# A change to a kernel

A Trainium2 kernel in raw Bass. Each change is traced through the code before it is run; then its result is given, and at the end why.

## The inputs

From the reference program:

~~~python
kernel_name = 'mk_conv_seq_d2_conv_nchw512_r2_3fd8e4'
~~~

The reference program's inputs, by name, type and shape:

~~~text
x: float32 [2, 256, 48, 48]
L0_conv_Wq: float32 [256, 256]
L0_conv_bq: float32 [256]
L0_conv_Wk: float32 [256, 256]
L0_conv_bk: float32 [256]
L0_conv_Wv: float32 [256, 256]
L0_conv_bv: float32 [256]
L0_conv_Wo: float32 [256, 256]
L0_conv_bo: float32 [256]
L0_conv_W1: float32 [1024, 256]
L0_conv_b1: float32 [1024]
L0_conv_g1: float32 [1024]
L0_conv_be1: float32 [1024]
L0_conv_W2: float32 [256, 1024]
L0_conv_b2: float32 [256]
L0_conv_g2: float32 [256]
L0_conv_be2: float32 [256]
L1_conv_g: float32 [1, 256, 1, 1]
L1_conv_w_qkv: float32 [768, 256]
L1_conv_w_out: float32 [256, 256]
L1_conv_b_out: float32 [256]
~~~

## The kernel

This version passes the check below. Parts that the changes do not touch are left out, as marked.

~~~python
from contextlib import ExitStack
import numpy as np
import concourse.bass as bass
from concourse import mybir
F32 = mybir.dt.float32
F32R = mybir.dt.float32r
I32 = mybir.dt.int32
ALU = mybir.AluOpType
ACT = mybir.ActivationFunctionType
AX = mybir.AxisListType
P = 128
B, C, N = 2, 256, 48 * 48
KC = C // P
HEADS, D = 8, 32
# ... lines 15 to 18 left out
SCALE = float(D) ** -0.5
BANK = 512
PAIR = 2 * P
PAIRS = N // PAIR
MCH = N // P
PRE = 6
PCOLS = N // PRE
PM = PCOLS // P
# ... lines 27 to 36 left out
TGROUPS = [(m, min(4, MCH - m)) for m in range(0, MCH, 4)]
NTG = len(TGROUPS)
def cols(start, n):
    return slice(start, start + n) if isinstance(start, int) else bass.ds(start, n)
class Tally:
    semaphore = None
def wait_alone(engine, semaphore, value):
    engine.wait_ge(semaphore, value)
    engine.sem_inc(Tally.semaphore, 1)
def constants(nc, ctx):
    sb = lambda name, shape, dt=F32: ctx.enter_context(nc.sbuf_tensor(name, shape, dt))
    k = {
        "ident": sb("ident", [P, P]),
        "ones": sb("ones", [P, P]),
        "ones_r": sb("ones_r", [P, P], F32R),
        "add_up": sb("add_up", [P, D]),
# ... lines 53 to 56 left out
    Tally.semaphore = ctx.enter_context(nc.semaphore("waits_alone"))
    with nc.Block() as block:
        @block.gpsimd
        def _(pool):
            pool.memset(k["ident"][:, :], 0.0).then_inc(made, 1)
            pool.wait_ge(made, 1)
            pool.affine_select(out=k["ident"][:, :], in_=k["ident"][:, :], compare_op=ALU.not_equal,
                               fill=1.0, base=0, pattern=[[-1, P]],
                               channel_multiplier=1).then_inc(made, 1)
# ... lines 66 to 76 left out
                dve.tensor_copy(k["add_up"][rows, :], k["ident"][rows, rows])
# ... lines 78 to 89 left out
        self.plain, self.preparing, self.before = plain, preparing, before
        self.head = PRE * preparing + (PAIRS - PRE) * plain
# ... lines 92 to 99 left out
class Shared:
    def __init__(self, nc, ctx, cst, xs, name, ahead, uses, q_use):
        sb = lambda n, shape, dt=F32: ctx.enter_context(nc.sbuf_tensor(name + n, shape, dt))
        sem = lambda n: ctx.enter_context(nc.semaphore(name + n))
        self.cst, self.xs, self.uses, self.q_use = cst, xs, uses, q_use
        self.ahead = ahead
        self.wq_s, self.wk_s, self.wv_s = sb("wq", [P, KC, 4 * D]), sb("wk", [P, KC, 4 * D]), sb("wv", [P, KC, D])
        self.bq_s, self.bk_s, self.bv_s = sb("bq", [P, HEADS + 1]), sb("bk", [P, HEADS + 1]), sb("bv", [D, HEADS + 1])
        self.k_raw, self.k_part = sb("k_raw", [P, PCOLS]), sb("k_part", [P, PCOLS], F32R)
        self.q_raw, self.q_part = sb("q_raw", [P, PAIR]), sb("q_part", [P, PAIR], F32R)
        self.k_stack = [sb(f"k_stack{n}", [P, N], F32R) for n in range(2)]
        self.q_stack = [sb(f"q_stack{n}", [P, PAIR], F32R) for n in range(2)]
        self.v_cols = sb("v_cols", [D, PCOLS])
        self.o_head = [sb(f"o_head{n}", [D, N]) for n in range(2)]
        self.bank = ctx.enter_context(nc.psum_tensor(name + "bank", [P, BANK], F32))
        self.x_loaded, self.bias_loaded = sem("x_loaded"), sem("bias_loaded")
        self.wq_loaded, self.wkv_loaded = sem("wq_loaded"), sem("wkv_loaded")
        self.buffers_set = sem("buffers_set")
        self.bank_filled, self.bank_kept = sem("bank_filled"), sem("bank_kept")
        self.k_stack_ready, self.q_stack_ready = sem("k_stack_ready"), sem("q_stack_ready")
        self.o_ready, self.o_stored = sem("o_ready"), sem("o_stored")
# ... lines 121 to 137 left out
        def per_head(h, h_next):
            sync.wait_ge(self.bank_filled, self.uses(h * B, PRE))
            load_projections(sync, (self.wk_s, self.wv_s), (w_k, w_v), h_next, self.wkv_loaded)
            store(h, 0)
            sync.wait_ge(self.bank_filled, self.uses(h * B + 1, PAIRS - self.ahead - 1) + self.q_use + 1)
            load_projections(sync, (self.wq_s,), (w_q,), h_next, self.wq_loaded)
            store(h, 1)
# ... lines 145 to 148 left out
    def bank_free(self, pe, use):
        if not (isinstance(use, int) and use == 0):
            wait_alone(pe, self.bank_kept, use)
    def project(self, pe, use, out, weights, b, col, n):
        self.bank_free(pe, use)
        for kc in range(KC):
# ... lines 155 to 157 left out
    def project_q(self, pe, use, b, i):
        self.project(pe, use, self.bank[:, 0:PAIR], self.wq_s, b, i * PAIR, PAIR)
    def project_k(self, pe, use, b, c):
        self.project(pe, use, self.bank[:, 0:PCOLS], self.wk_s, b, c * PCOLS, PCOLS)
    def project_v(self, pe, use, b, c):
        self.project(pe, use, self.bank[0:D, 0:PCOLS], self.wv_s, b, c * PCOLS, PCOLS)
    def turn_v(self, pe, use):
        self.bank_free(pe, use)
        for m in range(PM):
            last = pe.transpose(self.bank[:, D * m:D * m + D], self.v_cols[:, P * m:P * m + P],
                                self.cst["ident"][0:D, 0:D])
        last.then_inc(self.bank_filled, 1)
# ... lines 170 to 172 left out
    def keep_q(self, act, use, h, pairs_before):
        if not (isinstance(pairs_before, int) and pairs_before == 0):
            act.wait_ge(self.q_stack_ready, pairs_before)
        self.keep(act, use, self.q_raw[:, :], P, PAIR, self.bq_s[:, cols(h, 1)])
    def keep_k(self, act, use, h, chunks_before):
        if not (isinstance(chunks_before, int) and chunks_before == 0):
            act.wait_ge(self.k_stack_ready, chunks_before)
        self.keep(act, use, self.k_raw[:, :], P, PCOLS, self.bk_s[:, cols(h, 1)])
    def keep_v(self, act, use, h):
        self.keep(act, use, self.v_cols[:, :], D, PCOLS, self.bv_s[:, cols(h, 1)])
# ... lines 183 to 186 left out
    def split_k(self, pool, use, b, c, order):
        wait_alone(pool, self.bank_kept, use + 1)
        self.split(pool, self.k_raw[:, :], self.cst["k_low"], self.k_part[:, :],
                   self.k_stack[b][:, cols(c * PCOLS, PCOLS)], order, self.k_stack_ready)
    def split_q(self, pool, use, parity, order):
        wait_alone(pool, self.bank_kept, use + 1)
        self.split(pool, self.q_raw[:, :], self.cst["q_low"], self.q_part[:, :],
                   self.q_stack[parity][:, :], order, self.q_stack_ready)
def attention_top(nc, cst, xs, x, w_q, w_k, w_v, b_q, b_k, b_v, ao):
    ctx = ExitStack()
    with ctx:
        sb = lambda name, shape, dt=F32: ctx.enter_context(nc.sbuf_tensor("a_" + name, shape, dt))
        sem = lambda name: ctx.enter_context(nc.semaphore("a_" + name))
        uses = BankUses(plain=3, preparing=4, before=PRE + 3)
        sh = Shared(nc, ctx, cst, xs, "a_", 3, uses, 0)
        v_s = [sb(f"v{n}", [P, MCH, D]) for n in range(2)]
# ... lines 203 to 213 left out
        minus_max = [sb(f"minus_max{n}", [P, 2]) for n in range(2)]
        above = sb("above", [P, 2])
        sums, one_by_sum = sb("sums", [P, 2]), sb("one_by_sum", [P, 2])
        diagonal = [sb(f"diagonal{n}", [P, P]) for n in range(2)]
        parts = sb("parts", [P, PAIR])
        ps_s = ctx.enter_context(nc.psum_tensor("a_ps_s", [P, 5 * BANK], F32))
        ps_t = [ctx.enter_context(nc.psum_tensor(f"a_ps_t{n}", [P, BANK], F32)) for n in range(2)]
        scores_done, scores_kept = sem("scores_done"), sem("scores_kept")
        kth_ready = sem("kth_ready")
        penalty_ready, masked_ready, probs_ready = sem("penalty_ready"), sem("masked_ready"), sem("probs_ready")
        turned, turned_kept = sem("turned"), sem("turned_kept")
        diagonal_ready = sem("diagonal_ready")
        v_projected, v_cols_kept, v_turned, v_kept = (sem("v_projected"), sem("v_cols_kept"), sem("v_turned"),
                                                      sem("v_kept"))
        tops_taken, dve_order = sem("tops_taken"), sem("dve_order")
        block = ctx.enter_context(nc.Block())
        @block.sync
        def _(sync):
            for b in range(B):
                for kc in range(KC):
                    sync.dma_start(xs[:, kc, b, :], x[b, kc * P:kc * P + P, :]).then_inc(sh.x_loaded, 16)
            sh.load_first(sync, w_q, w_k, w_v, (b_q, b_k, b_v))
            sh.load_and_store(sync, w_q, w_k, w_v, ao,
                              lambda head: sync.wait_ge(sh.bank_kept, uses(head, PAIRS)))
        @block.tensor
        def _(pe):
            def score(tile, u, parity, b, first=False):
                if not first:
                    pe.wait_ge(scores_kept, tile)
                for c, n in SCOLS:
                    last = pe.matmul(ps_s[:, c:c + n], sh.q_stack[parity][:, P * u:P * u + P],
                                     sh.k_stack[b][:, c:c + n], start=True, stop=True)
                last.then_inc(scores_done, 1)
# ... lines 247 to 262 left out
            def project_v(b, c):
                for kc in range(KC):
                    last = pe.matmul(ps_t[0][0:D, 0:PCOLS], sh.wv_s[:, kc, :], xs[:, kc, b, cols(c * PCOLS, PCOLS)],
                                     start=kc == 0, stop=kc == KC - 1)
                last.then_inc(v_projected, 1)
            def turn_v(n):
                wait_alone(pe, v_cols_kept, n + 1)
                for m in range(PM):
                    last = pe.transpose(ps_t[1][:, D * m:D * m + D], sh.v_cols[:, P * m:P * m + P],
                                        cst["ident"][0:D, 0:D])
                last.then_inc(v_turned, 1)
# ... lines 274 to 339 left out
            def keep_v(b, c, n):
                wait_alone(act, v_turned, n + 1)
                act.activation(v_s[b][:, cols(c * PM, PM), :],
                               ps_t[1][:, 0:PM * D].rearrange("p (m d) -> p m d", d=D),
                               ACT.Copy).then_inc(v_kept, 1)
# ... lines 345 to 356 left out
            def exponentials(tile, u, parity):
                act.wait_ge(masked_ready, tile + 1)
                act.activation(probs[u][:, :], probs[u][:, :], ACT.Exp, scale=SCALE,
                               bias=minus_max[parity][:, u:u + 1], accum_out=sums[:, u:u + 1]
                               ).then_inc(probs_ready, 1)
# ... lines 362 to 428 left out
        def _(dve):
# ... lines 430 to 444 left out
            def diagonals(u):
                dve.tensor_scalar(diagonal[u][:, :], cst["ident"][:, :], one_by_sum[:, u:u + 1], None,
                                  ALU.mult).then_inc(diagonal_ready, 1)
# ... lines 448 to 493 left out
            def hand_on(pair, parity):
# ... lines 495 to 497 left out
                with dve.If(doubtful > 0):
                    for u in range(2):
                        dve.tensor_scalar(scratch[:, :], scores[2 * parity + u][:, :],
                                          best[:, u, TOPK - 1:TOPK], None, ALU.is_gt, ALU.add,
                                          accum_out=above[:, u:u + 1])
# ... lines 503 to 556 left out
def mlp(nc, cst, xs, ao, x1, w_o, b_o, w_1, b_1, g_1, be_1, w_2, b_2, g_2, be_2, g_rms):
    CW = BANK
    NCH = B * N // CW
    ctx = ExitStack()
    with ctx:
        sb = lambda name, shape, dt=F32: ctx.enter_context(nc.sbuf_tensor("m_" + name, shape, dt))
        sem = lambda name: ctx.enter_context(nc.semaphore("m_" + name))
# ... lines 564 to 574 left out
        ps_o = ctx.enter_context(nc.psum_tensor("m_ps_o", [P, KC, BANK], F32))
        ps_h = [ctx.enter_context(nc.psum_tensor(f"m_ps_h{n}", [P, BANK], F32)) for n in range(4)]
        xf = xs[:, :, :, :].rearrange("p k b n -> p k (b n)")
        first_ao_loaded, ao_loaded = sem("first_ao_loaded"), sem("ao_loaded")
        w1_loaded, w2_loaded, vec_loaded = sem("w1_loaded"), sem("w2_loaded"), sem("vec_loaded")
        proj_done, o_ready = sem("proj_done"), sem("o_ready")
# ... lines 581 to 588 left out
        block = ctx.enter_context(nc.Block())
# ... lines 590 to 592 left out
        def _(sync):
            sync.dma_start(wo_s[:, :, :], w_o.rearrange("(k p) o -> p k o", p=P)).then_inc(first_ao_loaded, 16)
            for kc in range(KC):
                src = ao[kc * P:kc * P + P, :].rearrange("p (c n) -> p c n", n=CW)
                sync.dma_start(hid[:, 0, MT - KC + kc, :], src[:, 0, :]).then_inc(first_ao_loaded, 16)
            for kc in range(KC):
                src = ao[kc * P:kc * P + P, :].rearrange("p (c n) -> p c n", n=CW)
# ... lines 600 to 612 left out
        def _(pe):
# ... lines 614 to 658 left out
        def _(act):
# ... lines 660 to 663 left out
            with act.Fori(0, NCH) as c:
                for mt in range(MT):
                    act.wait_ge(hid_done, c * MT + mt + 1)
                    act.activation(hid[:, c, mt, :], ps_h[mt % 4][:, :], ACT.Identity,
                                   bias=vec["b_1"][:, mt:mt + 1]).then_inc(hid_kept, 1)
# ... lines 669 to 671 left out
            def relu(c):
                for mt in range(MT):
                    act.activation(hid[:, c, mt, :], hid[:, c, mt, :], ACT.Relu, scale=scale1[:, mt:mt + 1],
                                   bias=shift1[:, mt:mt + 1]).then_inc(relu_done, 1)
            def keep_y(c):
                for oc in range(KC):
                    act.wait_ge(y_done, c * KC + KC)
                    act.activation(hid[:, c, oc, :], ps_o[:, oc, :], ACT.Identity,
                                   bias=vec["b_2"][:, oc:oc + 1]).then_inc(y_kept, 1)
# ... lines 681 to 688 left out
            with act.Fori(0, NCH) as c:
                for kc in range(KC):
                    last = act.activation(hid[:, c, kc, :], hid[:, c, kc, :], ACT.Identity,
                                          scale=scale2[:, kc:kc + 1], bias=shift2[:, kc:kc + 1])
# ... lines 693 to 700 left out
        def _(dve):
# ... lines 702 to 708 left out
            def hidden_stats(c):
                for mt in range(MT):
                    dve.wait_ge(hid_kept, c * MT + mt + 5)
                    last = dve.bn_stats(stats1[:, mt, cols(c * 6, 6)], hid[:, c, mt, :])
                return last
            def batchnorm(blocks, stats, mean, gamma, beta, scale, shift, var_ready, dev_ready, ready, order):
# ... lines 715 to 718 left out
                dve.tensor_scalar(mean[:, :, 1], mean[:, :, 1], BN_EPS, None, ALU.add).then_inc(var_ready, 1)
                dve.wait_ge(dev_ready, 1)
                dve.reciprocal(scale[:, :], mean[:, :, 1]).then_inc(bn_order, 1)
                dve.wait_ge(bn_order, order + 2)
                dve.tensor_tensor(scale[:, :], scale[:, :], gamma[:, :], ALU.mult).then_inc(bn_order, 1)
                dve.wait_ge(bn_order, order + 3)
                dve.tensor_tensor(shift[:, :], mean[:, :, 0], scale[:, :], ALU.mult).then_inc(bn_order, 1)
                dve.wait_ge(bn_order, order + 4)
                dve.tensor_tensor(shift[:, :], beta[:, :], shift[:, :], ALU.subtract).then_inc(ready, 1)
            dve.wait_ge(vec_loaded, 16 * 8)
            residual(0)
            with dve.Fori(0, NCH - 1) as c:
                residual(c + 1)
                hidden_stats(c)
            hidden_stats(NCH - 1).then_inc(bn_order, 1)
# ... lines 734 to 736 left out
            with dve.Fori(0, NCH) as c:
                for oc in range(KC):
                    dve.wait_ge(y_kept, c * KC + oc + 1 + KC)
                    dve.bn_stats(stats2[:, oc, cols(c * 6, 6)], hid[:, c, oc, :]).then_inc(xn_order, 1)
            dve.wait_ge(xn_order, NCH * KC)
            batchnorm(KC, stats2, mean2, vec["g_2"], vec["be_2"], scale2, shift2, var2_ready, dev2_ready,
                      bn2_ready, 5)
            with dve.Fori(0, NCH) as c:
                dve.wait_ge(y_scaled, c + 1)
                dve.tensor_tensor(hid[:, c, 0:KC, :], hid[:, c, 0:KC, :], xf[:, :, cols(c * CW, CW)],
                                  ALU.add).then_inc(x1_ready, 1)
            base = NCH * KC
            with dve.Fori(0, NCH) as c:
# ... lines 750 to 753 left out
                dve.reciprocal(norm, norm).then_inc(xn_order, 1)
                dve.wait_ge(xn_order, base + c * 2 + 2)
                for kc in range(KC):
                    dve.scalar_tensor_tensor(xf[:, kc, cols(c * CW, CW)], hid[:, c, kc, :],
                                             vec["g_rms"][:, kc:kc + 1], norm, ALU.mult, ALU.mult)
            xn = xf[:, :, :]
# ... lines 760 to 1072 stand in the diff
    return np.ascontiguousarray(v.reshape(-1, rows).T)
def kernel(**inputs):
    from concourse import bacc
    from concourse.bass_utils import run_bass_kernel_spmd
    a = {name: np.asarray(v) for name, v in inputs.items()}
    layer0 = {name[len("L0_conv_"):]: v for name, v in a.items() if name.startswith("L0_conv_")}
    qkv = a["L1_conv_w_qkv"]
    arrays = {
        "x": a["x"].reshape(B, C, N),
        "w_q0": per_head(layer0["Wq"]), "w_k0": per_head(layer0["Wk"]), "w_v0": per_head(layer0["Wv"]),
        "b_q": per_partition(layer0["bq"], D), "b_k": per_partition(layer0["bk"], D),
        "b_v": per_partition(layer0["bv"], D),
        "w_o": layer0["Wo"].T, "b_o": per_partition(layer0["bo"]),
        "w_1": layer0["W1"].T, "b_1": per_partition(layer0["b1"]),
        "g_1": per_partition(layer0["g1"]), "be_1": per_partition(layer0["be1"]),
# ... lines 1088 to 1094 stand in the diff
    nc = bacc.Bacc("TRN2", target_bir_lowering=False, num_devices=1)
    t = {name: nc.dram_tensor(name, v.shape, F32, kind="ExternalInput").ap() for name, v in arrays.items()}
    out = nc.dram_tensor("out", [B, C, N], F32, kind="ExternalOutput").ap()
    build(nc, t, out)
    result = run_bass_kernel_spmd(nc, [arrays], core_ids=[0])
    return result.results[0]["out"].reshape(B, C, 48, 48)
~~~

## The check

Each version is built for the chip and then run in the instruction-level simulator with its race detector on. The run must end, and the outputs must be finite and agree with the reference within bounds. A version can fail by a data race, a semaphore race, a deadlock, NaN or inf, wrong values, a read of memory that it has not written, or a refusal by the build. The simulator fills memory that was never written with NaN and refuses most reads of bytes that still belong to an earlier tile.

## Change 1, to the kernel above

~~~diff
--- before.py
+++ after.py
@@ -760,313 +760,336 @@
             dve.drain()
             dve.tensor_scalar(xn, xn, float(C) ** 0.5, None, ALU.mult).then_inc(xn_ready, 1)
             dve.wait_ge(xn_ready, 1)
-def attention_full(nc, cst, xs, w_q, w_k, w_v, ao):
+def project_heads(nc, cst, xs, w_q, w_k, w_v, q_parts, k_parts, v_all):
+    CW = BANK
+    NCH = B * N // CW
+    ctx = ExitStack()
+    with ctx:
+        sb = lambda name, shape, dt=F32: ctx.enter_context(nc.sbuf_tensor("p_" + name, shape, dt))
+        sem = lambda name: ctx.enter_context(nc.semaphore("p_" + name))
+        SLOTS = 4
+        w = sb("w", [P, 3, KC, C])
+        high = [sb(f"high{n}", [P, CW], F32R) for n in range(SLOTS)]
+        rest = [sb(f"rest{n}", [P, CW], F32R) for n in range(SLOTS)]
+        ps = [ctx.enter_context(nc.psum_tensor(f"p_ps{n}", [P, BANK], F32)) for n in range(SLOTS)]
+        ps_v = [ctx.enter_context(nc.psum_tensor(f"p_ps_v{n}", [P, C], F32)) for n in range(2)]
+        xf = xs[:, :, :, :].rearrange("p k b n -> p k (b n)")
+        w_loaded = sem("w_loaded")
+        qk_done, high_ready, rest_ready, stored = sem("qk_done"), sem("high_ready"), sem("rest_ready"), sem("stored")
+        v_done, v_kept = sem("v_done"), sem("v_kept")
+        block = ctx.enter_context(nc.Block())
+        pieces = [(c, t, oc) for c in range(NCH) for t in range(2) for oc in range(KC)]
+        @block.sync
+        def _(sync):
+            for t, src in enumerate((w_k, w_q, w_v)):
+                sync.dma_start(w[:, t, :, :], src.rearrange("(k p) o -> p k o", p=P)).then_inc(w_loaded, 16)
+            for n, (c, t, oc) in enumerate(pieces):
+                dst = (k_parts, q_parts)[t]
+                sync.wait_ge(high_ready, n + 1)
+                sync.dma_start(dst[0, oc * P:oc * P + P, c * CW:c * CW + CW], high[n % SLOTS][:, :].bitcast(F32)).then_inc(stored, 16)
+                sync.wait_ge(rest_ready, n + 1)
+                sync.dma_start(dst[1, oc * P:oc * P + P, c * CW:c * CW + CW], rest[n % SLOTS][:, :].bitcast(F32)).then_inc(stored, 16)
+            sync.wait_ge(stored, 32 * len(pieces))
+        @block.tensor
+        def _(pe):
+            pe.wait_ge(w_loaded, 48)
+            for n, (c, t, oc) in enumerate(pieces):
+                if n >= SLOTS:
+                    pe.wait_ge(rest_ready, n - SLOTS + 1)
+                for kc in range(KC):
+                    last = pe.matmul(ps[n % SLOTS][:, :], w[:, t, kc, P * oc:P * oc + P],
+                                     xf[:, kc, c * CW:c * CW + CW], start=kc == 0, stop=kc == KC - 1)
+                last.then_inc(qk_done, 1)
+                m = n
+                if m >= 2:
+                    pe.wait_ge(v_kept, m - 1)
+                for kc in range(KC):
+                    last = pe.matmul(ps_v[m % 2][:, :], xf[:, kc, P * m:P * m + P], w[:, 2, kc, :],
+                                     start=kc == 0, stop=kc == KC - 1)
+                last.then_inc(v_done, 1)
+        @block.scalar
+        def _(act):
+            for n in range(len(pieces)):
+                act.wait_ge(qk_done, n + 1)
+                if n >= SLOTS:
+                    act.wait_ge(stored, 32 * (n - SLOTS + 1))
+                act.activation(high[n % SLOTS][:, :], ps[n % SLOTS][:, :], ACT.Copy).then_inc(high_ready, 1)
+        @block.vector
+        def _(dve):
+            for n in range(len(pieces)):
+                dve.wait_ge(high_ready, n + 1)
+                dve.tensor_tensor(rest[n % SLOTS][:, :], ps[n % SLOTS][:, :], high[n % SLOTS][:, :].bitcast(F32),
+                                  ALU.subtract).then_inc(rest_ready, 1)
+                dve.wait_ge(v_done, n + 1)
+                dve.tensor_copy(v_all[:, n, :], ps_v[n % 2][:, :]).then_inc(v_kept, 1)
+HEAD_TILES = B * MCH
+AHEAD_Q = 3
+def load_key_parts(sync, k_stack, k_parts, h, b, loaded):
+    for quadrant in range(4):
+        src = k_parts[quadrant // 2].rearrange("(h d) n -> h d n", d=D)[h, :, b * N:b * N + N]
+        sync.dma_start(k_stack[b][D * quadrant:D * quadrant + D, :].bitcast(F32), src).then_inc(loaded, 16)
+def load_query_parts(sync, q_ring, q_parts, h, pair, loaded):
+    for half in range(2):
+        src = q_parts.rearrange("t (h d) n -> h t d n", d=D)[h, :, :, pair * PAIR:pair * PAIR + PAIR]
+        sync.dma_start(q_ring[pair % AHEAD_Q][2 * D * half:2 * D * half + 2 * D, :].bitcast(F32), src).then_inc(loaded, 16)
+def attention_full(nc, cst, q_parts, k_parts, v_all, o_all):
     ctx = ExitStack()
     with ctx:
         sb = lambda name, shape, dt=F32: ctx.enter_context(nc.sbuf_tensor("b_" + name, shape, dt))
         sem = lambda name: ctx.enter_context(nc.semaphore("b_" + name))
-        GROUPS, PER = MCH // 2, 2
-        ADDED_BY_POOL = 6
-        uses = BankUses(plain=3, preparing=6, before=3 * PRE + 3)
-        sh = Shared(nc, ctx, cst, xs, "b_", 3, uses, 2)
+        k_stack = [sb(f"k_stack{n}", [P, N], F32R) for n in range(2)]
+        q_ring = [sb(f"q_ring{n}", [P, PAIR], F32R) for n in range(AHEAD_Q)]
         v_s = [sb(f"v{n}", [P, MCH, D]) for n in range(2)]
-        expo = [sb(f"expo{n}", [P, MCH, PAIR]) for n in range(2)]
-        pool_sum = [sb(f"pool_sum{n}", [P, PER, PAIR]) for n in range(2)]
-        dve_sum = [sb(f"dve_sum{n}", [P, PER, PAIR]) for n in range(2)]
-        row_max = sb("row_max", [P, 2])
-        minus_max = [sb(f"minus_max{n}", [P, PAIR], F32R) for n in range(2)]
-        parts = sb("parts", [P, 2, PAIR])
-        whole = sb("whole", [P, P])
-        one_by_sum = sb("one_by_sum", [2 * D, P])
+        soft = [sb(f"soft{n}", [P, N]) for n in range(3)]
+        soft_t = sb("soft_t", [P, MCH, P])
+        minus_max = [sb(f"minus_max{n}", [P, 1]) for n in range(3)]
+        sums = [sb(f"sums{n}", [P, 1]) for n in range(2)]
+        one_by_sum = [sb(f"one_by_sum{n}", [P, 1]) for n in range(2)]
+        parts = sb("parts", [P, P])
         ps_s = ctx.enter_context(nc.psum_tensor("b_ps_s", [P, 5 * BANK], F32))
-        ps_t = [ctx.enter_context(nc.psum_tensor(f"b_ps_t{n}", [P, PER, PAIR], F32)) for n in range(2)]
-        scores_done, max_ready, diagonal_ready = sem("scores_done"), sem("max_ready"), sem("diagonal_ready")
-        shifted_done, expo_ready = sem("shifted_done"), sem("expo_ready")
-        pool_added, dve_added = sem("pool_added"), sem("dve_added")
-        one_by_sum_ready = sem("one_by_sum_ready")
+        ps_t = [ctx.enter_context(nc.psum_tensor(f"b_ps_t{n}", [P, BANK], F32)) for n in range(2)]
+        ps_o = ctx.enter_context(nc.psum_tensor("b_ps_o", [P, BANK], F32))
+        k_loaded, q_loaded, v_ready = [sem(f"k_loaded{b}") for b in range(B)], sem("q_loaded"), sem("v_ready")
+        scores_done, shifted_ready, soft_ready = sem("scores_done"), sem("shifted_ready"), sem("soft_ready")
+        turned, kept_by_dve, kept_by_act = sem("turned"), sem("kept_by_dve"), sem("kept_by_act")
+        weighed, parts_ready, added, o_ready = sem("weighed"), sem("parts_ready"), sem("added"), sem("o_ready")
+        inverse_ready = sem("inverse_ready")
+        BY_DVE, BY_ACT = 2, NTG - 2
         block = ctx.enter_context(nc.Block())
         @block.sync
         def _(sync):
-            sh.load_first(sync, w_q, w_k, w_v, None)
-            sh.load_and_store(sync, w_q, w_k, w_v, ao,
-                              lambda head: sync.wait_ge(sh.o_ready, (head + 1) * PAIRS + 1))
+            for b in range(B):
+                load_key_parts(sync, k_stack, k_parts, 0, b, k_loaded[b])
+                if b == 0:
+                    for pair in range(AHEAD_Q):
+                        load_query_parts(sync, q_ring, q_parts, 0, pair, q_loaded)
+            def per_head(h, h_next):
+                for pair in range(2 * PAIRS):
+                    sync.wait_ge(scores_done, h * HEAD_TILES + 2 * pair + 2)
+                    then = pair + AHEAD_Q
+                    load_query_parts(sync, q_ring, q_parts, h if then < 2 * PAIRS else h_next,
+                                     then % (2 * PAIRS), q_loaded)
+                    if pair % PAIRS == PAIRS - 1:
+                        b = pair // PAIRS
+                        load_key_parts(sync, k_stack, k_parts, h_next, b, k_loaded[b])
+            with sync.Fori(0, HEADS - 1) as h:
+                per_head(h, h + 1)
+            per_head(HEADS - 1, HEADS - 1)
+            sync.wait_ge(q_loaded, 32 * (HEADS * 2 * PAIRS + AHEAD_Q))
+            for b in range(B):
+                sync.wait_ge(k_loaded[b], 64 * (HEADS + 1))
+        @block.gpsimd
+        def _(pool):
+            pool.sem_inc(weighed, MCH + 1)
+            with pool.Fori(0, HEADS) as h:
+                for b in range(B):
+                    wait_alone(pool, weighed, h * HEAD_TILES + b * MCH + 1)
+                    pool.tensor_copy(v_s[b][:, :, :],
+                                     v_all[:, b * MCH:b * MCH + MCH, cols(h * D, D)]).then_inc(v_ready, 1)
         @block.tensor
         def _(pe):
-            def score(tile, u, parity, b, first=False):
+            pe.sem_inc(kept_by_act, BY_ACT)
+            pe.sem_inc(o_ready, 1)
+            def score(s, h, tile, first=False):
+                ahead, s = divmod(s, HEAD_TILES)
+                b, pair = s // MCH, s // 2
+                if s % 2 == 0:
+                    pe.wait_ge(q_loaded, (h + ahead) * (32 * 2 * PAIRS) + 32 * (pair + 1))
+                if s % MCH == 0:
+                    pe.wait_ge(k_loaded[b], (h + ahead) * 64 + 64)
                 if not first:
-                    pe.wait_ge(max_ready, tile)
+                    pe.wait_ge(shifted_ready, tile)
                 for c, n in SCOLS:
-                    last = pe.matmul(ps_s[:, c:c + n], sh.q_stack[parity][:, P * u:P * u + P],
-                                     sh.k_stack[b][:, c:c + n], start=True, stop=True)
+                    last = pe.matmul(ps_s[:, c:c + n], q_ring[pair % AHEAD_Q][:, P * (s % 2):P * (s % 2) + P],
+                                     k_stack[b][:, c:c + n], start=True, stop=True)
                 last.then_inc(scores_done, 1)
-            def shifted(pair, g, parity, b):
-                bank = ps_t[(parity + g) % 2]
-                if g == 0:
-                    pe.wait_ge(diagonal_ready, pair + 1)
-                pe.wait_ge(expo_ready, pair * GROUPS + g + 1)
-                for m in range(PER):
-                    block_of_k = sh.k_stack[b][:, P * (PER * g + m):P * (PER * g + m) + P]
-                    pe.matmul(bank[:, m, :], cst["ones_r"][:, :], minus_max[parity][:, :], start=True, stop=False)
-                    last = pe.matmul(bank[:, m, :], block_of_k, sh.q_stack[parity][:, :], start=False, stop=True)
-                last.then_inc(shifted_done, 1)
-            def weigh(pair, groups, parity, b):
-                for g in groups:
-                    pe.wait_ge(expo_ready, pair * GROUPS + g + 3)
-                    for m in range(PER * g, PER * g + PER):
-                        rows = slice(D * (m % 4), D * (m % 4) + D)
-                        pe.matmul(sh.bank[rows, 0:PAIR], v_s[b][:, m, :], expo[parity][:, m, :],
-                                  start=m < 4, stop=m + 4 >= MCH)
-            def add_up_keys(pair, parity):
-                pe.wait_ge(pool_added, (pair + 1) * (ADDED_BY_POOL - 1))
-                pe.wait_ge(dve_added, (pair + 1) * (GROUPS - ADDED_BY_POOL - 1))
-                for n, t in enumerate((pool_sum[parity], dve_sum[parity])):
-                    for m in range(PER):
-                        quadrant = PER * n + m
-                        last = pe.matmul(sh.bank[D * quadrant:D * quadrant + D, PAIR:2 * PAIR],
-                                         cst["ones"][:, 0:D], t[:, m, :], start=True, stop=True)
-                last.then_inc(sh.bank_filled, 1)
-            pe.wait_ge(sh.wkv_loaded, 80)
-            for c in range(PRE):
-                sh.project_k(pe, 3 * c, 0, c)
-                sh.project_v(pe, 3 * c + 1, 0, c)
-                sh.turn_v(pe, 3 * c + 2)
-            pe.wait_ge(sh.wq_loaded, 64)
-            for n in range(2):
-                sh.project_q(pe, 3 * PRE + n, 0, n)
-            pe.wait_ge(sh.k_stack_ready, PRE)
-            pe.wait_ge(sh.q_stack_ready, 1)
-            for u in range(2):
-                score(u, u, 0, 0, first=u == 0)
-            sh.project_q(pe, 3 * PRE + 2, 0, 2)
-            pe.wait_ge(sh.q_stack_ready, 2)
-            for g in range(GROUPS):
-                shifted(0, g, 0, 0)
-                if g in (1, 5):
-                    score(2 + g // 5, g // 5, 1, 0)
-            def step(pair, i, parity, h, b, head):
-                use = uses(head, i)
-                tail = isinstance(i, int)
-                b_1 = 1 - b if tail and i + 1 >= PAIRS else b
-                b_2 = 1 - b if tail and i + 2 >= PAIRS else b
-                next_shifted = lambda g: shifted(pair + 1, g, 1 - parity, b_1)
-                sh.bank_free(pe, use)
-                weigh(pair, range(0, 3), parity, b)
-                next_shifted(0)
-                weigh(pair, range(3, 6), parity, b)
-                next_shifted(1)
-                weigh(pair, range(6, 9), parity, b)
-                add_up_keys(pair, parity)
-                if tail and i + 2 == PAIRS:
-                    pe.wait_ge(sh.k_stack_ready, (head + 2) * PRE)
-                pe.wait_ge(sh.q_stack_ready, pair + 3)
-                score(2 * pair + 4, 0, parity, b_2)
-                next_shifted(2)
-                sh.bank_free(pe, use + 1)
-                for n in range(4):
-                    last = pe.matmul(sh.bank[D * n:D * n + D, 0:P], cst["add_up"][:, :],
-                                     parts[:, n // 2, P * (n % 2):P * (n % 2) + P], start=True, stop=True)
-                last.then_inc(sh.bank_filled, 1)
-                next_shifted(3)
-                if tail and i + 3 == PAIRS:
-                    pe.wait_ge(sh.wq_loaded, 64 * (h + b + 1))
-                if tail and i + 3 >= PAIRS:
-                    sh.project_q(pe, use + 2, 1 - b, i + 3 - PAIRS)
+            def turn(s, g, tile):
+                if g < BY_DVE:
+                    pe.wait_ge(kept_by_act, tile * BY_ACT + g + BY_ACT - 1)
+                elif g < 2 * BY_DVE:
+                    pe.wait_ge(kept_by_dve, tile * BY_DVE + g - 1)
                 else:
-                    sh.project_q(pe, use + 2, b, i + 3)
-                next_shifted(4)
-                if not tail:
-                    pe.wait_ge(sh.wkv_loaded, 80 * (h + b + 1))
-                    sh.project_k(pe, use + 3, 1 - b, i)
-                score(2 * pair + 5, 1, parity, b_2)
-                next_shifted(5)
-                if not tail:
-                    sh.project_v(pe, use + 4, 1 - b, i)
-                next_shifted(6)
-                if not tail:
-                    sh.turn_v(pe, use + 5)
-                next_shifted(7)
-                next_shifted(8)
-            over_steps(pe, step)
+                    pe.wait_ge(kept_by_act, tile * BY_ACT + g - 2 * BY_DVE + 1 + BY_ACT)
+                m0, n = TGROUPS[g]
+                for m in range(n):
+                    last = pe.transpose(ps_t[(NTG * s + g) % 2][:, P * m:P * m + P],
+                                        soft[s % 3][:, P * (m0 + m):P * (m0 + m) + P], cst["ident"][:, :])
+                last.then_inc(turned, 1)
+            def weigh(s, g, tile):
+                if g < BY_DVE:
+                    pe.wait_ge(kept_by_dve, tile * BY_DVE + g + 1)
+                else:
+                    pe.wait_ge(kept_by_act, tile * BY_ACT + g - BY_DVE + 1 + BY_ACT)
+                m0, n = TGROUPS[g]
+                for m in range(m0, m0 + n):
+                    rows = slice(D * (m % 4), D * (m % 4) + D)
+                    last = pe.matmul(ps_o[rows, 0:P], v_s[s // MCH][:, m, :], soft_t[:, m, :],
+                                     start=m < 4, stop=m + 4 >= MCH)
+                return last
+            def add_quadrants(tile):
+                pe.wait_ge(parts_ready, tile + 1)
+                pe.matmul(ps_o[:, P:P + D], parts[:, :], cst["add_up"][:, :], start=True, stop=True).then_inc(added, 1)
+            score(0, 0, 0, first=True)
+            score(1, 0, 1)
+            with pe.Fori(0, HEADS) as h:
+                for s in range(HEAD_TILES):
+                    tile = h * HEAD_TILES + s
+                    pe.wait_ge(soft_ready, tile + 1)
+                    turn(s, 0, tile)
+                    turn(s, 1, tile)
+                    if s:
+                        add_quadrants(tile - 1)
+                    score(s + 2, h, tile + 2)
+                    if s % MCH == 0:
+                        pe.wait_ge(v_ready, h * B + s // MCH + 1)
+                    pe.wait_ge(o_ready, tile + 1)
+                    for g in range(NTG):
+                        last = weigh(s, g, tile)
+                        if g + 2 < NTG:
+                            turn(s, g + 2, tile)
+                    last.then_inc(weighed, 1)
+                add_quadrants(h * HEAD_TILES + HEAD_TILES - 1)
         @block.scalar
         def _(act):
-            act.sem_inc(expo_ready, 2)
-            act.sem_inc(sh.o_ready, 1)
-            def keep_turned_v(use, b, c):
-                wait_alone(act, sh.bank_filled, use + 1)
-                act.activation(v_s[b][:, cols(c * PM, PM), :],
-                               sh.bank[:, 0:PM * D].rearrange("p (m d) -> p m d", d=D),
-                               ACT.Copy).then_inc(sh.bank_kept, 1)
-            def exponentials(pair, g, parity):
-                act.wait_ge(shifted_done, pair * GROUPS + g + 1)
-                act.activation(expo[parity][:, PER * g:PER * g + PER, :], ps_t[(parity + g) % 2][:, :, :],
-                               ACT.Exp, scale=SCALE).then_inc(expo_ready, 1)
-            act.wait_ge(sh.buffers_set, 1)
-            for c in range(PRE):
-                sh.keep_k(act, 3 * c, 0, c)
-                sh.keep_v(act, 3 * c + 1, 0)
-                keep_turned_v(3 * c + 2, 0, c)
-            for n in range(3):
-                sh.keep_q(act, 3 * PRE + n, 0, n)
-            for g in range(GROUPS):
-                exponentials(0, g, 0)
-            def step(pair, i, parity, h, b, head):
-                use = uses(head, i)
-                tail = isinstance(i, int)
-                next_exponentials = lambda g: exponentials(pair + 1, g, 1 - parity)
-                next_exponentials(0)
-                next_exponentials(1)
-                act.wait_ge(sh.bank_filled, use + 1)
-                act.activation(parts[:, :, :], sh.bank[:, :], ACT.Copy).then_inc(sh.bank_kept, 1)
-                next_exponentials(2)
-                act.wait_ge(sh.o_ready, pair + 1)
-                act.wait_ge(sh.bank_filled, use + 2)
-                act.activation(whole[:, :], sh.bank[:, 0:P], ACT.Copy).then_inc(sh.bank_kept, 1)
-                next_exponentials(3)
-                sh.keep_q(act, use + 2, h + b if tail and i + 3 >= PAIRS else h, pair + 3)
-                next_exponentials(4)
-                if not tail:
-                    sh.keep_k(act, use + 3, h + b, (head + 1) * PRE + i)
-                next_exponentials(5)
-                if not tail:
-                    sh.keep_v(act, use + 4, h + b)
-                next_exponentials(6)
-                if not tail:
-                    keep_turned_v(use + 5, 1 - b, i)
-                next_exponentials(7)
-                next_exponentials(8)
-            over_steps(act, step)
-        def add_groups(engine, added, total, pair, groups, parity):
-            block_of = lambda g: expo[parity][:, PER * g:PER * g + PER, :]
-            for n, g in enumerate(groups[1:]):
-                engine.wait_ge(expo_ready, pair * GROUPS + g + 3)
-                if n:
-                    engine.wait_ge(added, pair * (len(groups) - 1) + n)
-                engine.tensor_tensor(total[parity][:, :, :], total[parity][:, :, :] if n else block_of(groups[0]),
-                                     block_of(g), ALU.add).then_inc(added, 1)
-        @block.gpsimd
-        def _(pool):
-            def add_up(pair, parity):
-                add_groups(pool, pool_added, pool_sum, pair, range(ADDED_BY_POOL), parity)
-            for c in range(PRE):
-                sh.split_k(pool, 3 * c, 0, c, c + 1)
-            for n in range(2):
-                sh.split_q(pool, 3 * PRE + n, n, PRE + n + 1)
-            add_up(0, 0)
-            pool.wait_ge(shifted_done, GROUPS)
-            sh.split_q(pool, 3 * PRE + 2, 0, PRE + 3)
-            def step(pair, i, parity, h, b, head):
-                use = uses(head, i)
-                tail = isinstance(i, int)
-                splits = PRE + 3 + head * (PAIRS + PRE) + (PRE + i if tail else i * 2)
-                add_up(pair + 1, 1 - parity)
-                if not tail:
-                    sh.split_k(pool, use + 3, 1 - b, i, splits + 1)
-                pool.wait_ge(shifted_done, (pair + 2) * GROUPS)
-                sh.split_q(pool, use + 2, 1 - parity, splits + (1 if tail else 2))
-            over_steps(pool, step)
+            def exponentials(s, tile):
+                act.wait_ge(shifted_ready, tile + 1)
+                act.activation(soft[s % 3][:, :], soft[s % 3][:, :], ACT.Exp, scale=-1.0,
+                               bias=minus_max[s % 3][:, 0:1], accum_out=sums[s % 2][:, 0:1]).then_inc(soft_ready, 1)
+            exponentials(0, 0)
+            with act.Fori(0, HEADS) as h:
+                for s in range(HEAD_TILES):
+                    tile = h * HEAD_TILES + s
+                    exponentials(s + 1, tile + 1)
+                    for g in range(BY_DVE, NTG):
+                        m0, n = TGROUPS[g]
+                        act.wait_ge(turned, tile * NTG + g + 1)
+                        act.activation(soft_t[:, m0:m0 + n, :],
+                                       ps_t[(NTG * s + g) % 2][:, 0:n * P].rearrange("p (m q) -> p m q", q=P),
+                                       ACT.Copy).then_inc(kept_by_act, 1)
+                    act.wait_ge(weighed, tile + MCH + 2)
+                    act.activation(parts[:, :], ps_o[:, 0:P], ACT.Copy).then_inc(parts_ready, 1)
         @block.vector
         def _(dve):
-            def add_up(pair, parity):
-                add_groups(dve, dve_added, dve_sum, pair, range(ADDED_BY_POOL, GROUPS), parity)
-            def maximum(tile, u):
+            def shift(s, tile):
                 dve.wait_ge(scores_done, tile + 1)
-                dve.tensor_reduce(row_max[:, u:u + 1], ps_s[:, 0:N], AX.X, ALU.max).then_inc(max_ready, 1)
-            def diagonals(pair, parity):
-                dve.wait_ge(max_ready, 2 * pair + 2)
-                for u in range(2):
-                    last = dve.tensor_scalar(minus_max[parity][:, P * u:P * u + P], cst["ident"][:, :],
-                                             row_max[:, u:u + 1], -1.0, ALU.mult, ALU.mult)
-                last.then_inc(diagonal_ready, 1)
-            for t in (sh.bq_s, sh.bk_s, sh.bv_s):
-                last = dve.memset(t[:, :], 0.0)
-            last.then_inc(sh.buffers_set, 1)
-            for pair in range(2):
-                for u in range(2):
-                    maximum(2 * pair + u, u)
-                diagonals(pair, pair)
-            add_up(0, 0)
-            def step(pair, i, parity, h, b, head):
-                use = uses(head, i)
-                maximum(2 * pair + 4, 0)
-                wait_alone(dve, sh.bank_kept, use + 2)
-                dve.reciprocal(one_by_sum[:, :], whole[2 * D:4 * D, :]).then_inc(one_by_sum_ready, 1)
-                maximum(2 * pair + 5, 1)
-                wait_alone(dve, sh.o_stored, 16 * (head + 1))
-                dve.wait_ge(one_by_sum_ready, pair + 1)
-                for u in range(2):
-                    rows = slice(D * u, D * u + D)
-                    last = dve.tensor_tensor(sh.o_head[b][:, cols(i * PAIR + P * u, P)], whole[rows, :],
-                                             one_by_sum[rows, :], ALU.mult)
-                last.then_inc(sh.o_ready, 1)
-                diagonals(pair + 2, parity)
-                add_up(pair + 1, 1 - parity)
-            over_steps(dve, step)
-def output(nc, xs, ao, x1, w_out, b_out, out):
-    CW = N // PRE
-    CHB = N // CW
+                dve.tensor_scalar(soft[s % 3][:, :], ps_s[:, 0:N], -SCALE, None, ALU.mult, ALU.min,
+                                  accum_out=minus_max[s % 3][:, 0:1]).then_inc(shifted_ready, 1)
+            def finish(s, h, tile):
+                dve.wait_ge(added, tile + 1)
+                dve.wait_ge(inverse_ready, tile + 1)
+                dve.tensor_scalar(o_all[:, s, cols(h * D, D)], ps_o[:, P:P + D], one_by_sum[s % 2][:, 0:1], None,
+                                  ALU.mult).then_inc(o_ready, 1)
+            shift(0, 0)
+            shift(1, 1)
+            with dve.Fori(0, HEADS) as h:
+                for s in range(HEAD_TILES):
+                    tile = h * HEAD_TILES + s
+                    for g in range(BY_DVE):
+                        m0, n = TGROUPS[g]
+                        dve.wait_ge(turned, tile * NTG + g + 1)
+                        dve.tensor_copy(soft_t[:, m0:m0 + n, :],
+                                        ps_t[(NTG * s + g) % 2][:, 0:n * P].rearrange("p (m q) -> p m q", q=P)
+                                        ).then_inc(kept_by_dve, 1)
+                    dve.wait_ge(soft_ready, tile + 1)
+                    dve.reciprocal(one_by_sum[s % 2][:, :], sums[s % 2][:, :]).then_inc(inverse_ready, 1)
+                    if s:
+                        finish(s - 1, h, tile - 1)
+                    shift(s + 2, tile + 2)
+                finish(HEAD_TILES - 1, h, h * HEAD_TILES + HEAD_TILES - 1)
+def output(nc, cst, o_all, x1, w_out, b_out, out):
+    CW = BANK
+    NCH = B * N // CW
     ctx = ExitStack()
     with ctx:
         sb = lambda name, shape, dt=F32: ctx.enter_context(nc.sbuf_tensor("o_" + name, shape, dt))
         sem = lambda name: ctx.enter_context(nc.semaphore("o_" + name))
         w, bias = sb("w", [P, KC, C]), sb("bias", [P, KC])
-        a, y = sb("a", [P, KC, B * N]), sb("y", [P, KC, B * N])
-        ps = ctx.enter_context(nc.psum_tensor("o_ps", [P, KC, BANK], F32))
-        w_loaded, a_loaded = sem("w_loaded"), [sem(f"a_loaded{b}") for b in range(B)]
-        proj_done, added, stored = sem("proj_done"), sem("added"), sem("stored")
+        a, y = [sb(f"a{n}", [P, KC, CW]) for n in range(2)], sb("y", [P, KC, B * N])
+        ps_t = [ctx.enter_context(nc.psum_tensor(f"o_ps_t{n}", [P, CW], F32)) for n in range(4)]
+        ps = [ctx.enter_context(nc.psum_tensor(f"o_ps{n}", [P, CW], F32)) for n in range(4)]
+        w_loaded, x_loaded = sem("w_loaded"), sem("x_loaded")
+        turned, a_ready, proj_done, added, stored = (sem("turned"), sem("a_ready"), sem("proj_done"), sem("added"),
+                                                     sem("stored"))
         block = ctx.enter_context(nc.Block())
         @block.sync
         def _(sync):
             sync.dma_start(w[:, :, :], w_out.rearrange("(k p) o -> p k o", p=P)).then_inc(w_loaded, 16)
             sync.dma_start(bias[:, :], b_out).then_inc(w_loaded, 16)
-            for b in range(B):
-                for kc in range(KC):
-                    for t, src in ((a, ao), (y, x1)):
-                        sync.dma_start(t[:, kc, b * N:b * N + N],
-                                       src[kc * P:kc * P + P, b * N:b * N + N]).then_inc(a_loaded[b], 16)
-            for b in range(B):
-                with sync.Fori(0, CHB) as c:
-                    sync.wait_ge(added, c + b * CHB + 2)
-                    sync.dma_start(out[b].rearrange("(k p) n -> p k n", p=P)[:, :, cols(c * CW, CW)],
-                                   y[:, :, cols(c * CW + b * N, CW)]).then_inc(stored, 16)
-            sync.wait_ge(stored, 16 * B * CHB)
+            for kc in range(KC):
+                sync.dma_start(y[:, kc, :], x1[kc * P:kc * P + P, :]).then_inc(x_loaded, 16)
+            for c in range(NCH):
+                for oc in range(KC):
+                    sync.wait_ge(added, KC * c + oc + 1)
+                    col = c * CW
+                    while col < c * CW + CW:
+                        b = col // N
+                        n = min(c * CW + CW, b * N + N) - col
+                        sync.dma_start(out[b, P * oc:P * oc + P, col - b * N:col - b * N + n],
+                                       y[:, oc, col:col + n]).then_inc(stored, 16)
+                        col += n
+            sync.wait_ge(stored, 16 * KC * (NCH + 1))
         @block.tensor
         def _(pe):
-            pe.sem_inc(added, 1)
             pe.wait_ge(w_loaded, 32)
-            for b in range(B):
-                pe.wait_ge(a_loaded[b], 64)
-                with pe.Fori(0, CHB) as c:
-                    pe.wait_ge(added, c + b * CHB + 1)
-                    for oc in range(KC):
-                        for kc in range(KC):
-                            last = pe.matmul(ps[:, oc, 0:CW], w[:, kc, P * oc:P * oc + P],
-                                             a[:, kc, cols(c * CW + b * N, CW)], start=kc == 0, stop=kc == KC - 1)
+            def turn(c):
+                for kc in range(KC):
+                    n = KC * c + kc
+                    if n >= 4:
+                        pe.wait_ge(a_ready, n - 3)
+                    for m in range(4):
+                        last = pe.transpose(ps_t[n % 4][:, P * m:P * m + P],
+                                            o_all[:, 4 * c + m, P * kc:P * kc + P], cst["ident"][:, :])
+                    last.then_inc(turned, 1)
+            turn(0)
+            for c in range(NCH):
+                if c + 1 < NCH:
+                    turn(c + 1)
+                pe.wait_ge(a_ready, KC * c + KC)
+                for oc in range(KC):
+                    n = KC * c + oc
+                    if n >= 4:
+                        pe.wait_ge(added, n - 3)
+                    for kc in range(KC):
+                        last = pe.matmul(ps[n % 4][:, :], w[:, kc, P * oc:P * oc + P], a[c % 2][:, kc, :],
+                                         start=kc == 0, stop=kc == KC - 1)
                     last.then_inc(proj_done, 1)
+        @block.scalar
+        def _(act):
+            for c in range(NCH):
+                if c >= 2:
+                    act.wait_ge(proj_done, KC * (c - 1))
+                for kc in range(KC):
+                    n = KC * c + kc
+                    act.wait_ge(turned, n + 1)
+                    act.activation(a[c % 2][:, kc, :], ps_t[n % 4][:, :], ACT.Copy).then_inc(a_ready, 1)
         @block.vector
         def _(dve):
             dve.wait_ge(w_loaded, 32)
-            for b in range(B):
-                dve.wait_ge(a_loaded[b], 64)
-                with dve.Fori(0, CHB) as c:
-                    dve.wait_ge(proj_done, c + b * CHB + 1)
-                    for oc in range(KC):
-                        y_c = y[:, oc, cols(c * CW + b * N, CW)]
-                        last = dve.scalar_tensor_tensor(y_c, ps[:, oc, 0:CW], bias[:, oc:oc + 1], y_c,
-                                                        ALU.add, ALU.add)
-                    last.then_inc(added, 1)
+            dve.wait_ge(x_loaded, 16 * KC)
+            for c in range(NCH):
+                for oc in range(KC):
+                    n = KC * c + oc
+                    dve.wait_ge(proj_done, n + 1)
+                    y_c = y[:, oc, c * CW:c * CW + CW]
+                    dve.scalar_tensor_tensor(y_c, ps[n % 4][:, :], bias[:, oc:oc + 1], y_c,
+                                             ALU.add, ALU.add).then_inc(added, 1)
 def build(nc, t, out):
     ao0 = nc.dram_tensor("ao0", [C, B * N], F32).ap()
     x1 = nc.dram_tensor("x1", [C, B * N], F32).ap()
-    ao1 = nc.dram_tensor("ao1", [C, B * N], F32).ap()
+    q_parts = nc.dram_tensor("q_parts", [2, C, B * N], F32).ap()
+    k_parts = nc.dram_tensor("k_parts", [2, C, B * N], F32).ap()
     ctx = ExitStack()
     with ctx:
+        cst = constants(nc, ctx)
         xs = ctx.enter_context(nc.sbuf_tensor("xs", [P, KC, B, N], F32))
-        cst = constants(nc, ctx)
         attention_top(nc, cst, xs, t["x"], t["w_q0"], t["w_k0"], t["w_v0"], t["b_q"], t["b_k"], t["b_v"], ao0)
         mlp(nc, cst, xs, ao0, x1, t["w_o"], t["b_o"], t["w_1"], t["b_1"], t["g_1"], t["be_1"],
             t["w_2"], t["b_2"], t["g_2"], t["be_2"], t["g_rms"])
-        attention_full(nc, cst, xs, t["w_q1"], t["w_k1"], t["w_v1"], ao1)
-        output(nc, xs, ao1, x1, t["w_out"], t["b_out"], out)
+        o_all = ctx.enter_context(nc.sbuf_tensor("o_all", [P, B * MCH, C], F32))
+        with nc.sbuf_tensor("v_all", [P, B * MCH, C], F32) as v_all:
+            project_heads(nc, cst, xs, t["w_q1"], t["w_k1"], t["w_v1"], q_parts, k_parts, v_all)
+            attention_full(nc, cst, q_parts, k_parts, v_all, o_all)
+        output(nc, cst, o_all, x1, t["w_out"], t["b_out"], out)
 def per_head(w):
     return np.ascontiguousarray(w.reshape(HEADS, D, KC, P).transpose(0, 3, 2, 1))
 def per_partition(v, rows=P):
@@ -1088,7 +1111,7 @@
         "w_2": layer0["W2"].T, "b_2": per_partition(layer0["b2"]),
         "g_2": per_partition(layer0["g2"]), "be_2": per_partition(layer0["be2"]),
         "g_rms": per_partition(a["L1_conv_g"]),
-        "w_q1": per_head(qkv[0:C]), "w_k1": per_head(qkv[C:2 * C]), "w_v1": per_head(qkv[2 * C:3 * C]),
+        "w_q1": qkv[0:C].T, "w_k1": qkv[C:2 * C].T, "w_v1": qkv[2 * C:3 * C].T,
         "w_out": a["L1_conv_w_out"].T, "b_out": per_partition(a["L1_conv_b_out"]),
     }
     arrays = {name: np.ascontiguousarray(v) for name, v in arrays.items()}
~~~

### Trace

1. The diff, in order.
- `project_heads` is new: SBUF `w`, `high[4]`, `rest[4]`, PSUM `ps[4]`, `ps_v[2]` of `[P, C]`. Its semaphores are `w_loaded, qk_done, high_ready, rest_ready, stored, v_done, v_kept`.
- `load_key_parts` and `load_query_parts` are new and fill `k_stack[b]` and `q_ring[pair % 3]`.
- `attention_full` is rewritten around `soft[3]`, `soft_t`, `sums[2]`, `ps_s`, `ps_t[2]`, `ps_o`.
- `output` is rewritten: `a[2]`, `y`, four `ps_t`, four `ps`.
- `build` adds DRAM `q_parts` and `k_parts`, SBUF `o_all` and `v_all`. The host passes `w_q1, w_k1, w_v1` as plain transposes.

2. Space. MCH = 18, B*N = 4608, NCH = 9. In attention, `xs`, `o_all` and `v_all` take 36864 bytes each per partition. `k_stack` takes 18432, `soft` 27648, `soft_t` 9216, `v_s` 4608, `q_ring` 3072. That is near 174 KB plus constants, well below about 208 KiB. PSUM in attention is 5+2+1 = 8 banks, in output 4+4 = 8.

3. Piece counts. `pieces` has 9*2*2 = 36 entries, which equals B*MCH, so `v_all[:, n, :]` is fully written. `w_loaded` is awaited at 48, the total of its three DMAs. PE reuses `ps[n % 4]` after `rest_ready >= n-3`. `rest` itself follows `high_ready`, so ACT and DVE use that bank one after the other. This closes.

4. Are the two `ps_v` tensors in separate banks? Each is 256 fp32, half a bank. PE at m=1 writes `ps_v[1]` with no wait on `v_kept`, while DVE may copy `ps_v[0]`. If both halves lie in one bank, that is an unordered access to one bank and quadrant. The printed lines do not give the addresses, so this stays possible.

5. The store ring. Sync issues the store of `high[0]`, then `rest[0]`, and does not await either before the stores for n=1, 2, 3. All increment `stored` by 16. At n=4 ACT runs `act.wait_ge(stored, 32 * (n - SLOTS + 1))`, which is 32, and then overwrites `high[0]`. Can 32 be reached without both stores of n=0? Up to eight DMAs are in flight on one semaphore, and each posts its increments engine by engine. The Trainium skill's page on DMA says completion is not FIFO per issuing engine, and that early increments of a later DMA can fill the count awaited for an earlier one. Nothing between those stores waits on `stored`; `high_ready` and `rest_ready` track ACT and DVE only. The wait can therefore be met by different increments, and the slot's reader is not proved finished. This suspicion stays open to the end.

6. Query ring. Sync issues pairs 0, 1, 2 at the start, two DMAs each, all on `q_loaded`. PE first waits `q_loaded >= 32`, then reads `q_ring[0]`. Six DMAs can supply that 32, so pair 1's increments may stand in for pair 0's. In the middle, at pair 5, `scores_done >= 12` issues pair 8 while pairs 6 and 7 may be pending; the same ambiguity recurs. `k_loaded[b]` differs: its four loads are awaited as a whole at 64, and the next set starts only after that batch's scores are done, so it closes.

7. Turn and weigh counts. TGROUPS has sizes 4,4,4,4,2, so BY_DVE = 2 and BY_ACT = 3. Tile 0: `turn` g=0 and g=1 wait `kept_by_act` 2 and 3, met by the initial 3. g=2 waits `kept_by_dve >= 1`, g=3 waits 2, g=4 waits `kept_by_act >= 4`, ACT's first copy of this tile. Tile 1: g=0 waits 5, which is ACT's second copy of tile 0 (g=3), the former user of that bank. g=1 waits 6, the copy of g=4. Since 5*36 is even, the parity carries across heads. `soft_t` is overwritten only after the next tile's `turned`, which PE posts after all of this tile's weighing; matmuls complete in program order. Closed.

8. The other rings. `soft` slot (s+2)%3 was used by tile s-1, whose turns precede `score(s+2)` on PE, and 36 % 3 = 0. `sums[(s+1)%2]` was read by the reciprocal of s-1, which precedes `shift(s+1)`, and ACT awaits that. PE awaits the `o_ready` of the finish of s-1 before it posts the `turned` of tile s+1, and DVE awaits that before the reciprocal of s+1, so `one_by_sum` is safe too. `minus_max` holds the minimum of -SCALE*score, and `scale=-1.0` gives exp(SCALE*(score-max)). The finite arithmetic holds.

9. Initial increments. Pool adds 19 to `weighed`; its waits at h=0 are 1 and 19, at h=1 they are 37 (18 tiles weighed) and 55 (36 tiles). ACT's first wait is 20. PE cannot weigh before `v_ready`, which follows the initial increment. `o_ready` starts at 1, so tile t waits for finish t-1. `ps_o` passes PE, ACT, PE, DVE under `weighed`, `parts_ready`, `added`, `o_ready`. No cycle appears: `score(s+2)` needs shift s+1, done in DVE's preceding iteration.

10. Last trips. At h=7 sync loads 3 + 8*18 = 147 pairs in all, and waits 32*147. Each `k_loaded` reaches 64*9. Tiles 288 and 289 are scored and shifted, and nothing needs a further tile. Closed.

11. Operands. Pool copies SBUF to SBUF. The query source is `[2, 32, 256]` against a `[64, 256]` destination, with equal element counts; whether the builder takes this is not shown. High and rest products cover all four combinations.

12. Output. Chunk 4 straddles N = 2304, giving two stores per `oc`, so 2*10 = 20 stores and 320, equal to `16 * KC * (NCH + 1)`. `a[c % 2]` is reused after `proj_done >= KC*(c-1)`, and both PSUM rings use n-3. Closed.

13. Weighing. The ambiguous partial waits on `stored` (from n=4) and on `q_loaded` (first score) are present whatever the engine speeds, and no other line resolves them. The `ps_v` half-banks come second, since their placement is unseen. The forecast is a semaphore race, met first on `stored`. Should the check accept same-queue order, the riskiest access is the overwrite of `high[n % 4]`, guarded only by that wait.

Verdict before the run: it fails with a semaphore race (chance of passing: 32 in 100).

### Result

The version failed with a semaphore race.

~~~text
SemaphoreRace: Activation (I-6669) waits for semaphore $160 p_stored >= 32, which can be met by SP (I-6300) (incremented it to 16), SP (I-6302) (incremented it to 32) and also by SP (I-6312) (incremented it to 112), SP (I-6314) (incremented it to 128): on hardware the wait may pass after either.
~~~

## Trying a fix

Step 5 found it: SP's I-6300 and I-6302 (16, 32) are piece 0's stores, I-6312 and I-6314 (112, 128) piece 3's. Slot semaphores repair `p_stored`, and step 6's `q_loaded`. Step 4's `ps_v` tensors are widened to `BANK` columns each, as a guard, since their placement is unseen.

~~~diff
--- before.py
+++ after.py
@@ -773,8 +773,9 @@
         rest = [sb(f"rest{n}", [P, CW], F32R) for n in range(SLOTS)]
         ps = [ctx.enter_context(nc.psum_tensor(f"p_ps{n}", [P, BANK], F32)) for n in range(SLOTS)]
-        ps_v = [ctx.enter_context(nc.psum_tensor(f"p_ps_v{n}", [P, C], F32)) for n in range(2)]
+        ps_v = [ctx.enter_context(nc.psum_tensor(f"p_ps_v{n}", [P, BANK], F32)) for n in range(2)]
         xf = xs[:, :, :, :].rearrange("p k b n -> p k (b n)")
         w_loaded = sem("w_loaded")
-        qk_done, high_ready, rest_ready, stored = sem("qk_done"), sem("high_ready"), sem("rest_ready"), sem("stored")
+        qk_done, high_ready, rest_ready = sem("qk_done"), sem("high_ready"), sem("rest_ready")
+        stored = [sem(f"stored{n}") for n in range(SLOTS)]
         v_done, v_kept = sem("v_done"), sem("v_kept")
         block = ctx.enter_context(nc.Block())
@@ -787,8 +788,9 @@
                 dst = (k_parts, q_parts)[t]
                 sync.wait_ge(high_ready, n + 1)
-                sync.dma_start(dst[0, oc * P:oc * P + P, c * CW:c * CW + CW], high[n % SLOTS][:, :].bitcast(F32)).then_inc(stored, 16)
+                sync.dma_start(dst[0, oc * P:oc * P + P, c * CW:c * CW + CW], high[n % SLOTS][:, :].bitcast(F32)).then_inc(stored[n % SLOTS], 16)
                 sync.wait_ge(rest_ready, n + 1)
-                sync.dma_start(dst[1, oc * P:oc * P + P, c * CW:c * CW + CW], rest[n % SLOTS][:, :].bitcast(F32)).then_inc(stored, 16)
-            sync.wait_ge(stored, 32 * len(pieces))
+                sync.dma_start(dst[1, oc * P:oc * P + P, c * CW:c * CW + CW], rest[n % SLOTS][:, :].bitcast(F32)).then_inc(stored[n % SLOTS], 16)
+            for slot in range(SLOTS):
+                sync.wait_ge(stored[slot], 32 * (len(pieces) // SLOTS))
         @block.tensor
         def _(pe):
@@ -805,5 +807,5 @@
                     pe.wait_ge(v_kept, m - 1)
                 for kc in range(KC):
-                    last = pe.matmul(ps_v[m % 2][:, :], xf[:, kc, P * m:P * m + P], w[:, 2, kc, :],
+                    last = pe.matmul(ps_v[m % 2][:, 0:C], xf[:, kc, P * m:P * m + P], w[:, 2, kc, :],
                                      start=kc == 0, stop=kc == KC - 1)
                 last.then_inc(v_done, 1)
@@ -813,5 +815,5 @@
                 act.wait_ge(qk_done, n + 1)
                 if n >= SLOTS:
-                    act.wait_ge(stored, 32 * (n - SLOTS + 1))
+                    act.wait_ge(stored[n % SLOTS], 32 * (n // SLOTS))
                 act.activation(high[n % SLOTS][:, :], ps[n % SLOTS][:, :], ACT.Copy).then_inc(high_ready, 1)
         @block.vector
@@ -822,5 +824,5 @@
                                   ALU.subtract).then_inc(rest_ready, 1)
                 dve.wait_ge(v_done, n + 1)
-                dve.tensor_copy(v_all[:, n, :], ps_v[n % 2][:, :]).then_inc(v_kept, 1)
+                dve.tensor_copy(v_all[:, n, :], ps_v[n % 2][:, 0:C]).then_inc(v_kept, 1)
 HEAD_TILES = B * MCH
 AHEAD_Q = 3
@@ -832,5 +834,5 @@
     for half in range(2):
         src = q_parts.rearrange("t (h d) n -> h t d n", d=D)[h, :, :, pair * PAIR:pair * PAIR + PAIR]
-        sync.dma_start(q_ring[pair % AHEAD_Q][2 * D * half:2 * D * half + 2 * D, :].bitcast(F32), src).then_inc(loaded, 16)
+        sync.dma_start(q_ring[pair % AHEAD_Q][2 * D * half:2 * D * half + 2 * D, :].bitcast(F32), src).then_inc(loaded[pair % AHEAD_Q], 16)
 def attention_full(nc, cst, q_parts, k_parts, v_all, o_all):
     ctx = ExitStack()
@@ -850,5 +852,6 @@
         ps_t = [ctx.enter_context(nc.psum_tensor(f"b_ps_t{n}", [P, BANK], F32)) for n in range(2)]
         ps_o = ctx.enter_context(nc.psum_tensor("b_ps_o", [P, BANK], F32))
-        k_loaded, q_loaded, v_ready = [sem(f"k_loaded{b}") for b in range(B)], sem("q_loaded"), sem("v_ready")
+        k_loaded, v_ready = [sem(f"k_loaded{b}") for b in range(B)], sem("v_ready")
+        q_loaded = [sem(f"q_loaded{n}") for n in range(AHEAD_Q)]
         scores_done, shifted_ready, soft_ready = sem("scores_done"), sem("shifted_ready"), sem("soft_ready")
         turned, kept_by_dve, kept_by_act = sem("turned"), sem("kept_by_dve"), sem("kept_by_act")
@@ -876,5 +879,6 @@
                 per_head(h, h + 1)
             per_head(HEADS - 1, HEADS - 1)
-            sync.wait_ge(q_loaded, 32 * (HEADS * 2 * PAIRS + AHEAD_Q))
+            for slot in range(AHEAD_Q):
+                sync.wait_ge(q_loaded[slot], 32 * (HEADS * 2 * PAIRS // AHEAD_Q + 1))
             for b in range(B):
                 sync.wait_ge(k_loaded[b], 64 * (HEADS + 1))
@@ -895,5 +899,6 @@
                 b, pair = s // MCH, s // 2
                 if s % 2 == 0:
-                    pe.wait_ge(q_loaded, (h + ahead) * (32 * 2 * PAIRS) + 32 * (pair + 1))
+                    pe.wait_ge(q_loaded[pair % AHEAD_Q],
+                               (h + ahead) * (32 * 2 * PAIRS // AHEAD_Q) + 32 * (pair // AHEAD_Q + 1))
                 if s % MCH == 0:
                     pe.wait_ge(k_loaded[b], (h + ahead) * 64 + 64)
~~~

Each wait now counts every increment issued on its slot. The slot's next DMA follows that wait through `high_ready` or `scores_done`. Final counts are 9 * 32 for each of four store slots and 49 * 32 for each of three query slots; 18 pairs divide by 3, so slots hold across heads. PSUM in `project_heads` is six banks. The remaining risk is a fault in `attention_full` or `output` that the early stop hid. Chance of passing: 77 in 100.

The patched version passed the check.

The run confirms that the patched version meets the check; it was not run on a chip. The `stored` hunks cure the reported race and keep the ring of four store slots. The `q_loaded` and `ps_v` hunks were not run alone, so neither is proven necessary. The `ps_v` hunks widen each of the two tensors to `BANK` columns, six banks in all in `project_heads`, to guard against a placement that the printed lines do not show.

## Why change 1 failed

The rule comes from the message and from the Trainium skill's DMA page, as step 5 applies it: a wait for one transfer's count proves nothing about that transfer when increments of other transfers, ordered neither after the wait nor after the increments that it counts, can fill the count. A chip could be harmed: ACT may overwrite `high[0]`, and then DVE `rest[0]`, while a store still reads it. Before the change the key and query parts stayed in SBUF, handed on by `k_stack_ready` and `q_stack_ready`, so no such store existed.

The trace in hindsight. The forecast was right. Step 5 decided it: it found the partial wait with eight stores in flight, and the message confirms that.

Step 6 named a second fault, the shared `q_loaded`. The message does not mention it and no run tests it alone. The patched version removes it with one semaphore per ring slot: 6 pair loads per head per slot, ending at 32 * 49.

Step 4 rested on unseen bank addresses. The patched version widens each `ps_v` tensor to `BANK` columns, so its pass does not tell whether the half banks were shared. Step 11's doubt whether the builder accepts the query source is settled, since the patched version keeps that source and passes.

To carry over. When a change adds a ring of buffers moved by DMA, check whether a wait for one slot's transfers uses a semaphore that transfers of other slots, still in flight, also increment. If so, and those increments are ordered neither after the wait nor after the increments that it counts, the wait does not prove that slot's transfers are done.
